# A change to a kernel

A Trainium2 kernel in Tile. Each change is traced through the code before it is run; then its result is given, and at the end why.

## The inputs

From the reference program:

~~~python
kernel_name = 'mk_flamingo_gated_d4_seqx_r8_0dbdb7'
~~~

The reference program's inputs, by name, type and shape:

~~~text
x: float32 [2, 256, 256]
ctx_2048: float32 [2, 512, 256]
mask_BxS2_bk0: bool [2, 512]
g_xattn: float32 [4]
g_ffn: float32 [4]
L0_ffn_W_up: float32 [1024, 256]
L0_ffn_W_gate: float32 [1024, 256]
L0_ffn_W_down: float32 [256, 1024]
L1_xattn_Wq: float32 [256, 2048]
L1_xattn_Wk: float32 [256, 2048]
L1_xattn_Wv: float32 [256, 2048]
L1_xattn_Wo: float32 [2048, 256]
L1_ffn_w_gate_up: float32 [2048, 256]
L1_ffn_w_down: float32 [256, 1024]
L2_xattn_Wq: float32 [256, 256]
L2_xattn_Wg: float32 [256, 256]
L2_xattn_bg: float32 [256]
L2_xattn_Wkv: float32 [512, 256]
L2_xattn_Wo: float32 [256, 256]
L2_ffn_router_w: float32 [256, 8]
L2_ffn_gate_w: float32 [8, 256, 512]
L2_ffn_up_w: float32 [8, 256, 512]
L2_ffn_down_w: float32 [8, 512, 256]
L3_ffn_router: float32 [256, 8]
L3_ffn_w_up_gate: float32 [8, 256, 352]
L3_ffn_w_down: float32 [8, 176, 256]
L3_ffn_shared_w_up_gate: float32 [256, 1408]
L3_ffn_shared_w_down: float32 [704, 256]
~~~

## The kernel

This version passes the check below. Parts that the changes do not touch are left out, as marked.

~~~python
from collections import deque
from contextlib import ExitStack
from functools import partial
import concourse.bass as bass
import concourse.tile as tile
from concourse import mybir
from concourse.masks import make_identity
from concourse._compat import with_exitstack
F32 = mybir.dt.float32
F32R = mybir.dt.float32r
I32 = mybir.dt.int32
U8 = mybir.dt.uint8
# ... lines 13 to 15 left out
P = 128
NT = 4
D = 256
T = NT * P
B = 2
M = 512
# ... lines 22 to 29 left out
EPS = 2.0 ** -12
# ... lines 31 to 38 left out
def flamingo(ctx: ExitStack, tc: tile.TileContext, a: dict, out: bass.AP):
    nc = tc.nc
    def pool(name, bufs, space=None):
        kw = {} if space is None else {"space": space}
# ... lines 43 to 45 left out
    q2 = pool("q2", Q2)
    q1 = pool("q1", 4)
    small = pool("small", 6)
    ps_acc = pool("ps_acc", 2, bass.MemoryType.PSUM)
    x = const.tile([P, NT, D], F32, name="x")
    nat = pool("nat", 1)
    ctx_nat = nat.tile([P, B, 2, 2 * D], F32, tag="nat", name="ctx_nat")
    turned_ctx = pool("turned_ctx", 1)
    ctxT = turned_ctx.tile([P, B, 2, M], F32, tag="ctxT", name="ctxT")
    graw = const.tile([P, 8], F32, name="graw")
    def load_context(queue, tile, b):
        if tile is not ctxT:
            queue.dma_start(tile[:, b], a["ctx"][b * M : (b + 1) * M, :].rearrange("(h p r) d -> p h (r d)", p=P, r=2))
        else:
            queue.dma_start(ctxT[:, b],
                            a["ctxT"][:, b * M : (b + 1) * M].rearrange("(k p) m -> p k m", p=P))
# ... lines 62 to 65 left out
    load_context(nc.sync, ctxT, 0)
    nc.scalar.dma_start(graw[:, 0:4], a["g_xattn"].partition_broadcast(P))
    nc.scalar.dma_start(graw[:, 4:8], a["g_ffn"].partition_broadcast(P))
    slab = pool("slab", 1)
    def pair(i, name, dtype=F32):
        return slab.tile([P, 2, WCOLS], dtype, tag=f"p{i}", name=name)
# ... lines 72 to 75 left out
    def load_group(g):
        w = pair((0, 1, 2, 0)[g], "w1").rearrange("p s c -> p (s c)")
# ... lines 78 to 80 left out
    w0 = pair(5, "w0")
# ... lines 82 to 84 left out
    load_context(nc.sync, ctxT, 1)
    w0_q = pair(2, "w0_q")
    l0_w.append(load(w0_q[:, 0, :], "l0_down"))
    l1_w = [load_group(0), load_group(1)]
    mask_words = const.tile([P, 2], I32, name="mask_words")
# ... lines 90 to 105 left out
    busy = ps_acc.tile([P, P], F32, tag="acc", name="busy")
    for _ in range(WARM):
        nc.tensor.matmul(busy, lhsT=ones, rhs=ones, start=True, stop=True)
    before = const.tile([P, P], F32R, name="before")
    nc.gpsimd.affine_select(out=before, in_=ones, compare_op=ALU.is_gt, fill=0.0, base=0,
# ... lines 111 to 139 left out
    def behind(i, j, reason):
        tc.add_manual_dep(i.ins, j.ins.name, mybir.DependencyInfo(
            mybir.DependencyClass.NoSync, mybir.DependencyReason.DATA), reason=reason)
    turn = [0]
    def evict(dst, src):
        turn[0] ^= 1
        if turn[0]:
            nc.vector.tensor_copy(dst, src)
        else:
            nc.scalar.copy(dst, src)
    pending = deque()
    def later(fn, lag=2):
        pending.append(fn)
# ... lines 153 to 157 left out
    line, pool_line, pe_line = [], [], []
    def inline(i, line=line):
        if line:
            if line[-1] is not None:
                behind(i, line[-1], "in the order of the text")
            line[:] = [i]
# ... lines 164 to 175 left out
    def norm_tiles(take, xn=None):
        ready = 0 if xn is None else NT
        if xn is None:
            xn = q4.tile([P, NT, D], F32, tag="q4", name="xn")
        for n in range(NT):
# ... lines 181 to 183 left out
            for k in range(2):
                inline(nc.tensor.transpose(tr[:, k, :], xn[:, n, k * P : (k + 1) * P], ident), pe_line)
# ... lines 186 to 189 left out
    def batch(t, k, ts=slice(0, T)):
        return t[:, ts.start // 256 : ts.stop // 256, k, :]
    def normed_T(keep=False):
        xT = q4.tile([P, B, 2, 256], F32, tag="q4", name="xT")
        xn = norm_tiles(lambda n, tr: nc.scalar.copy(tokens(xT, n), tr))
# ... lines 195 to 201 left out
    def mm(shape=None):
        return ps_mm.tile(shape or [P, 512], F32, tag="mm", name="mm")
    def chain(dst, pairs):
        for i, (lhsT, rhs) in enumerate(pairs):
            inline(nc.tensor.matmul(dst, lhsT=lhsT, rhs=rhs, start=(i == 0), stop=(i == len(pairs) - 1)), pe_line)
    def add_to_x(n, acc, scalar, cols=slice(0, D)):
        return inline(nc.vector.scalar_tensor_tensor(x[:, n, cols], acc, scalar, x[:, n, cols], ALU.mult, ALU.add))
    def softmax_rows(scores, total):
        nmax = small.tile([P, 1], F32, tag="nmax", name="nmax")
        nc.vector.reduce_max(nmax, scores, axis=AX.X, negate=True)
        pr = q2.tile([P, M], F32, tag="q2", name="prob")
# ... lines 213 to 215 left out
    def load_table(fn, last, why):
        t = small.tile([P, 1], F32, tag="warm", name="warm", bufs=1)
        behind(nc.scalar.activation(t, eps_ln, fn), last, why)
    def hidden(xT, chunks, act_w, lin_w, hT, both_w=None, pause=lambda ci, b: False):
        ps = {}
        for ci, (off, sz), ts in by_batch(chunks):
            if sz == 64:
                p = mm()
                chain(p, [(both_w(k), batch(xT, k)) for k in range(2)])
                s = q2.tile([P, T], F32, tag="q2", name="silu")
# ... lines 226 to 228 left out
            if ci not in ps:
                ps[ci] = mm(), mm()
            pa, pb = ps[ci]
            for w, p in ((act_w, pa), (lin_w, pb)):
                chain(p[:sz, ts], [(w(k, off, sz), batch(xT, k, ts)) for k in range(2)])
            if ts.stop == T:
                s = q2.tile([P, T], F32, tag="q2", name="silu")
                silus[:] = [nc.scalar.activation(s[:sz, :], pa[:sz, :], AF.Silu)]
                nc.vector.tensor_mul(hT[ci // 2][:sz, ci % 2, :], s[:sz, :], pb[:sz, :])
            if pause(ci, ts.stop // T):
# ... lines 239 to 241 left out
    def down(hT, chunks, w, scalar, tiles=range(NT)):
        for n in tiles:
            acc = ps_acc.tile([P, D], F32, tag="acc", name="acc")
            chain(acc, [(hT[ci // 2][hidden_rows(sz), ci % 2, n * P : (n + 1) * P], w(ci, hidden_rows(sz)))
                        for ci, (_, sz) in enumerate(chunks)])
            add_to_x(n, acc, scalar(n))
    signs, scales, bounds, parts = [], [], [], []
    def ternary_sum(w):
        part = small.tile([P, 1], F32, tag="tq", name="tq_part")
        inline(nc.vector.tensor_reduce(part, w, AX.X, ALU.add, apply_absolute_value=True))
        parts.append(part)
    def ternary_total(tot, w):
        return nc.tensor.matmul(tot, lhsT=ones, rhs=parts[w], start=True, stop=True)
    def ternary_scale(tot):
# ... lines 256 to 259 left out
        scales.append(sc[:, 0:1])
        bounds.append(sc)
    below = deque()
    def ternary_below(w):
        for i in range(2):
# ... lines 265 to 267 left out
            below.append((wi, sc, t))
    def ternary_signs():
        for _ in range(2):
            wi, sc, t = below.popleft()
            signs.append(q4.tile([P, 1024], F32R, tag="q4", name="signs"))
            inline(nc.vector.scalar_tensor_tensor(signs[-1], wi, sc[:, 1:2], t, ALU.is_gt, ALU.subtract))
    def halves(hi, lo, v):
        top = q2.tile([P, T], F32, tag="q2", name="top")
        nc.vector.tensor_scalar(top.bitcast(I32), v.bitcast(I32), -4096, None, ALU.bitwise_and)
        nc.scalar.copy(hi, top)
# ... lines 278 to 284 left out
    vo = pair(3, "vo").rearrange("p s (x h i c) -> p s x h i c", x=4, i=2, c=32)
    ctxT_rows = ctxT.rearrange("p b k (i r) -> p b k i r", r=2)
    line.append(None)
# ... lines 288 to 301 left out
    for n in range(2):
# ... lines 303 to 308 left out
        stats.append((mv[:, 0:1], rstd))
# ... lines 310 to 312 left out
    pool_line.append(last_const)
    load_table(AF.Exp, root, "one table after the other")
# ... lines 315 to 323 left out
    def in_turn(i):
        if pe_last:
            behind(i, pe_last[-1], "in turn, as each change of tiling drains the array")
        pe_last[:] = [i]
    def l0_scores(n, i, half):
        b, hf = n // 2, n % 2
        ps = [ps_l0.tile([P, 2, D], F32, tag="s0", name="s0") for _ in range(4)]
# ... lines 331 to 336 left out
        es = [q2.tile([P, 2, D], F32, tag="q2", name="e0") for _ in range(4)]
        for j in range(4):
            exps.append(nc.scalar.activation(es[j], ps[j], AF.Exp))
# ... lines 340 to 354 left out
    def l0_exchange(mixed, scale=False, end=False):
        p = ps_acc.tile([P, 2, D], F32, tag="acc", name="den") if end else ps_l0.tile([P, 2, D], F32, tag="s0", name="den")
# ... lines 357 to 361 left out
    def l0_finish(n, den, mixed):
        r = q1.tile([P, D], F32, tag="q1", name="r0")
        inline(nc.vector.reciprocal(r, den))
        sums.append(mixed[:, 1, :])
# ... lines 366 to 369 left out
    mixed, acc, es, stats, sums = {}, {}, {}, {}, []
    for s in range(18):
        n = s // 4
        if s < 16:
            es[s] = l0_scores(n, s // 2 % 2, s % 2)
        if 1 <= s <= 16:
            m, i, half = (s - 1) // 4, (s - 1) // 2 % 2, (s - 1) % 2
            if half == 0:
                acc[m, i] = ps_acc.tile([P, D], F32, tag="acc", name="acc")
            l0_values(m, i, half, es.pop(s - 1), acc[m, i])
        if s == 0:
            ternary_sum(l0_w[0])
            ternary_sum(l0_w[1])
        if s == 3:
            behind(nc.scalar.activation(tg, graw, AF.Tanh), exps[-5], "with the table of exponentials")
            p = ps_l0.tile([P, 2, D], F32, tag="s0", name="tot")
            for w in range(2):
                in_turn(ternary_total(p[:, w, 0:1], w))
            for w in range(2):
                ternary_scale(p[:, w, 0:1])
            ternary_below(0)
            value_columns(1)
            queries([2, 3], rest)
        if s % 4 == 2 and s < 16:
            mixed[n] = q2.tile([P, 2, D], F32, tag="q2", name="mixed")
            l0_join(0, acc[n, 0], mixed[n])
            if n == 0:
                rest = [norm_stats(m) for m in (2, 3)]
            else:
                ternary_signs()
        if s % 4 == 0 and s:
            l0_join(1, acc[n - 1, 1], mixed[n - 1])
            if n > 1:
                norm_apply(n - 2, xn0, stats[n - 2])
        if s % 4 == 1 and s > 1:
            den = l0_exchange(mixed[n - 1], n == 2, n == 4)
            r = l0_finish(n - 1, den, mixed[n - 1])
            stats[n - 1] = norm_stats(n - 1)
            if n == 1:
                ternary_sum(l0_w[2])
            if n < 3:
                ternary_below(n)
# ... lines 412 to 418 stand in the diff
    ps_mm = pool("ps_mm", 4, bass.MemoryType.PSUM)
    ps_tr = pool("ps_tr", 2, bass.MemoryType.PSUM)
    HD = 128
    def l1_values_tile(g):
        return pair(4 + g % 2, "v1").rearrange("p s (m c) -> p (s m) c", m=4)
    def whole_values(v, mt):
        p = mm()
# ... lines 426 to 446 stand in the diff
        nc.gpsimd.tensor_sub(dst[1], src, t)
        nc.vector.scalar_tensor_tensor(dst[2], dst[1].bitcast(F32), -1.0 / EPS, t, ALU.mult, ALU.add)
    def three(same, cross, left, right):
        for k in range(2):
            for i in range(2):
                inline(nc.tensor.matmul(same, lhsT=left(i, k), rhs=right(i, k), start=(k == 0 and i == 0), stop=(k == 1 and i == 1)), pe_line)
        for k in range(2):
            inline(nc.tensor.matmul(cross, lhsT=left(2, k), rhs=right(2, k), start=(k == 0), stop=(k == 1)), pe_line)
    def joined(dst, same, cross, scale=1.0):
        nc.scalar.mul(dst, cross, -EPS * scale)
        return inline(nc.vector.scalar_tensor_tensor(dst, same, (1.0 + EPS) * scale, dst, ALU.mult, ALU.add))
    def parted(dst, left, right):
        same, cross = mm(), mm()
        three(same, cross, left, right)
        joined(dst, same, cross)
    def head_parts(h, i, w=None):
        if w is None:
            w = q4.tile([P, 3, 2, HD], F32R, tag="q4", name="h_parts")
        t = q2.tile([P, 2, HD], F32, tag="q2", name="h_top")
        weight_parts([w[:, j] for j in range(3)], l1_w[h // 4][i][:, :, (h % 4) * HD : (h % 4 + 1) * HD], t)
        return w
    def wide_parts(w, src, k):
        t = q2.tile([P, 512], F32, tag="q2", name="w_top")
        weight_parts([x[:, k, :] for x in w], src[:, k, :], t)
    def value_tiles():
        return [q4.tile([P, 2, 512], F32R, tag="q4", name="v_parts") for _ in range(3)]
    def keys_half(kT, w, b):
        parted(kT[:, b * M : (b + 1) * M], lambda i, k: w[:, i, k, :], lambda i, k: ctx_parts[i][:, b, k, :])
    def context_tile(mt):
        return lambda i, k: ctx_parts[i][:, mt // 4, k, mt % 4 * P : (mt % 4 + 1) * P]
    def values_tile(v, w, mt):
        parted(v[:, mt, :], context_tile(mt), lambda i, k: w[i][:, k, :])
    def transposed(pr, dst, view=None):
        tr = ps_tr.tile([P, 4, P], F32, tag="tr", name="tr")
        for c in range(4):
            inline(nc.tensor.transpose(tr[:, c, :], pr[:, c * P : (c + 1) * P] if view is None else view(pr, c), ident), pe_line)
        evict(dst, tr)
    def dense_ffn(layer, xT, act, lin, dn, pause):
        aw = act.rearrange("p (k e) -> p k e", k=2)
        lw = lin.rearrange("p (k e) -> p k e", k=2)
        dw = dn.rearrange("p (c d) -> p c d", d=D)
        hT = [q4.tile([P, 2, T], F32, tag="q4", name="hT") for _ in range(4)]
        for _ in hidden(xT, FCH, lambda k, o, s: aw[:, k, o : o + s], lambda k, o, s: lw[:, k, o : o + s], hT, pause=pause):
            pass
        down(hT, FCH, lambda c, s: dw[:, c, :], lambda n: gf(layer))
    def ternary_ffn():
        xs = [q4.tile([P, B, 2, 256], F32R, tag="q4", name="xs") for _ in range(2)]
        def split(n, tr):
            top = q1.tile([P, 2, P], F32, tag="q1", name="topx")
# ... lines 496 to 502 stand in the diff
                inline(nc.tensor.transpose(tr[:, k, :], xn0[:, n, k * P : (k + 1) * P], ident), pe_line)
# ... lines 504 to 510 stand in the diff
        outs = [ps_acc.tile([P, T], F32, tag="acc", name="outT") for _ in range(2)]
        def l0_down(c, h):
            w = signs[4 + c // 4].rearrange("p (c d) -> p c d", d=D)[:, c % 4, :]
            for dh in range(2):
                for i in range(2):
                    nc.tensor.matmul(outs[dh], lhsT=w[:, dh * P : (dh + 1) * P], rhs=h[:, i, :],
                                     start=(c == 0 and i == 0), stop=(c == 7 and i == 1))
# ... lines 518 to 534 stand in the diff
                nc.vector.tensor_mul(s, s, ps[c][1])
                h = q4.tile([P, 2, T], F32R, tag="q4", name="hT")
                halves(h[:, 0, :], h[:, 1, :], s)
                later(lambda c=c, h=h: l0_down(c, h), 1)
        flush()
        for dh in range(2):
            p = outs[dh]
            o = q2.tile([P, T], F32, tag="q2", name="o0")
            nc.scalar.copy(o, p)
            tr = ps_tr.tile([P, NT, P], F32, tag="tr", name="tr")
            for n in range(NT):
# ... lines 546 to 551 stand in the diff
        p = mm()
# ... lines 553 to 559 stand in the diff
        whole_keys(0, b)
    xT = q4.tile([P, B, 2, 256], F32, tag="q4", name="xT")
    def turned_x(n, tr):
        nc.scalar.copy(tokens(xT, n), tr)
        if n == 1:
            whole_keys(1, 0)
    norm_tiles(turned_x)
    whole_keys(1, 1)
    def l1_scores(b, qT, kT):
        cols = slice(b * 256, (b + 1) * 256)
        es = []
        for half in range(2):
            s = mm([P, 2, D])
            for k in range(2):
                c = b * M + (2 * half + k) * P
                chain(s[:, k, :], [(kT[:, c : c + P], qT[:, cols])])
            e = q2.tile([P, 2, D], F32, tag="q2", name="e1")
            nc.scalar.activation(e, s, AF.Exp)
            es.append(e)
        t = q2.tile([P, 2, D], F32, tag="q2", name="t1")
        nc.vector.tensor_add(t, es[0], es[1])
        total = q1.tile([P, D], F32, tag="q1", name="total1")
        nc.vector.tensor_add(total, t[:, 0, :], t[:, 1, :])
        return es, total
    def l1_attend(b, hl, v, es, oT):
        acc = ps_acc.tile([P, D], F32, tag="acc", name="acc")
        chain(acc, [(v[:, b * 4 + c, hl * HD : (hl + 1) * HD], es[c // 2][:, c % 2, :]) for c in range(4)])
        nc.scalar.copy(oT[:, b * 256 : (b + 1) * 256], acc)
    def l1_sums(totals):
        den = ps_acc.tile([P, D], F32, tag="acc", name="den1")
        for j, t in enumerate(totals):
            inline(nc.tensor.matmul(den[32 * j : 32 * j + 32, :], lhsT=ones[:, 0:32], rhs=t, start=True, stop=True), pe_line)
        d = q2.tile([P, D], F32, tag="q2", name="d1")
        rows = 32 * len(totals)
        nc.scalar.copy(d[0:rows, :], den[0:rows, :])
        return d
    def l1_scales(sums, part):
        r, g = (small.tile(list(sums.shape), F32, tag=f"{nm}{sums.shape[2]}", name=nm, bufs=2) for nm in ("rsum", "gsum"))
        inline(nc.vector.reciprocal(r, sums))
        inline(nc.vector.tensor_scalar_mul(g, r, gx(1)))
        for t, v in ((all_t, sums), (all_r, r)):
            nc.gpsimd.tensor_add(t[:, 0:part], t[:, 0:part], v.rearrange("p i j -> p (i j)"))
        return g
    def l1_turned(d, groups=4):
        tr = ps_acc.tile([P, 2, P], F32, tag="acc", name="tr1")
        rows = 32 * groups
        for i in range(2):
            inline(nc.tensor.transpose(tr[:, i, 0:rows], d[0:rows, i * P : (i + 1) * P], ident[0:rows, 0:rows]), pe_line)
        sums = small.tile([P, 2, groups], F32, tag=f"sum{groups}", name="sum1", bufs=2)
        nc.scalar.copy(sums, tr[:, :, 0:rows:32])
        return l1_scales(sums, 2 * groups)
    def l1_out(h, oT, tiles=range(NT), tile=lambda: ps_acc.tile([P, 2, D], F32, tag="acc", name="acc")):
# ... lines 612 to 617 left out
        def add(g, n, j=None):
            j = 2 * (h % 2) + n // 2 if j is None else j
# ... lines 620 to 622 left out
    def l1_done(h):
        if h == 3:
            l1_w.append(load_group(3))
        if h == 7:
            w = pair(1, "ffn1")
            ffn1.extend([load(w[:, 0, :], "l1_gate"), load(w[:, 1, :], "l1_up")])
        if h == 11:
            w = pair(2, "ffn1_l2")
            ffn1.extend([load(w[:, 0, :], "l1_down"), load(w[:, 1, :], "l2_attn")])
# ... lines 632 to 636 left out
    def query(h):
        qT = q2.tile([P, T], F32, tag="q2", name="qT")
# ... lines 639 to 643 left out
        same, cross = (ps_tr.tile([P, T], F32, tag="tr", name="q1") for _ in range(2))
# ... lines 645 to 649 left out
    held = w_values = q_next = None
# ... lines 651 to 653 left out
    def parts_of_x(b):
        src = xT[:, b].rearrange("p k t -> p (k t)")
        hi, rest, diff = (t[:, b].rearrange("p k t -> p (k t)") for t in x_parts)
        top, low = (q2.tile([P, 512], F32, tag="q2", name=nm) for nm in ("x_top", "x_low"))
        cut(top, src)
        nc.scalar.copy(hi, top)
        nc.gpsimd.tensor_sub(low, src, top)
        nc.scalar.mul(rest, low, 1.0 / EPS)
        nc.vector.tensor_sub(diff, top, rest.bitcast(F32))
    for h in range(16):
        g, hl = h // 4, h % 4
        v = v_next if hl == 0 else v
        kT = keys.pop(h)
        oTs[h] = q2.tile([P, T], F32, tag="q2", name="oT")
        if hl == 0 and g < 3:
            v_next = l1_values_tile(g + 1)
        ahead = h + 1 in w_keys
        if ahead:
            keys[h + 1] = q4.tile([P, B * M], F32, tag="q4", name="kT")
        for b in range(B):
# ... lines 674 to 689 left out
            if h == 0:
                if b == 0:
                    x_two = turned_ctx.tile([P, 2, B, 2, 256], F32R, tag="ctxT", name="x_two")
# ... lines 693 to 707 left out
            if hl and g < 3:
                n = 2 * (hl - 1) + b
                for mt in ([n], [4, 5], [6, 7])[max(0, n - 3)]:
                    values_tile(v_next, w_values, mt)
        qT = q_next
    for t in (line, pool_line):
        t.append(None)
    on_tr = lambda: ps_tr.tile([P, 2, D], F32, tag="tr", name="wo1")
    on_mm = partial(mm, [P, 2, D])
# ... lines 717 to 721 left out
    den = ps_acc.tile([P, 2, 1], F32, tag="acc", name="den1")
# ... lines 723 to 732 left out
    nc.scalar.copy(sums, den)
# ... lines 734 to 741 left out
    ctx_nat = nat.tile([P, B, 2, 2 * D], F32, tag="nat", name="ctx_nat3")
    ctxT = turned_ctx.tile([P, B, 2, M], F32, tag="ctxT", name="ctxT2")
    for b in range(B):
        load_context(nc.sync, ctxT, b)
    gu2_tiles = {i: pair(i, "gu2") for i in (0, 3, 4, 5)}
# ... lines 747 to 753 left out
    iota_i = q4.tile([P, SL + 1], I32, tag="q4", name="iota_i")
# ... lines 755 to 757 left out
    own_i = small.tile([P, QUADS], I32, tag="own_i", name="own_i", bufs=1)
# ... lines 759 to 772 left out
    ids = small.tile([P, 2 * NT], I32, tag="ids", name="ids", bufs=1)
# ... lines 774 to 777 left out
    def negatives(z):
        t = q2.tile(list(z.shape), F32, tag="q2", name="fm")
# ... lines 780 to 782 left out
    def positives(dst, z, t):
        inline(nc.vector.scalar_tensor_tensor(dst, z, 0.0, t, ALU.max, ALU.add))
    def early_products(mt):
        same, cross = (ps_acc.tile([P, 512], F32, tag="acc", name="kv2") for _ in range(2))
        three(same, cross, context_tile(mt), lambda i, k: w_kv2[i][:, k, :])
        return same, cross
    def early_keys2(mt, same, cross):
        z = q2.tile([P, D], F32, tag="q2", name="z2")
        joined(z, same[:, 0:D], cross[:, 0:D])
        joined(v2[0][:, mt, :, 0:P], *(p[:, D : 2 * D].rearrange("p (k e) -> p k e", k=2) for p in (same, cross)))
        positives(k2[0][:, mt, :], z, negatives(z))
    xT = q4.tile([P, B, 2, 256], F32, tag="q4", name="xT")
    def turned1(n):
        tr = ps_tr.tile([P, 2, P], F32, tag="tr", name="tr")
        for k in range(2):
            inline(nc.tensor.transpose(tr[:, k, :], xn[:, n, k * P : (k + 1) * P], ident), pe_line)
        nc.scalar.copy(tokens(xT, n), tr)
    def pause1(ci, b):
# ... lines 801 to 804 left out
        if (ci, b) == (1, 1):
            for t in (line, pool_line, pe_line):
# ... lines 807 to 815 left out
    def load_dn2(i):
        t = pair(i, "dn2")
        for k in range(2):
            e = len(dn2)
            nc.sync.dma_start(t[:, k, :].rearrange("p (e c) -> p e c", e=2), a["l2_dn_all"][e : e + 2].rearrange("e p c -> p e c"))
            dn2.extend(t[:, k, :].rearrange("p (e c) -> p e c", e=2)[:, i, :] for i in range(2))
    load_dn2(1)
    zero = q2.tile([P, D + 1], F32, tag="q2", name="zero")
    nc.gpsimd.memset(zero, 0.0)
    nc.gpsimd.iota(zero[:, D : D + 1].bitcast(I32), pattern=[[0, 1]], base=4096, channel_multiplier=0)
# ... lines 826 to 831 left out
    load_table(AF.Exp, silus[0], "the table of exponentials with tanh")
    half_bg = small.tile([P, 2], F32, tag="half_bg", name="half_bg", bufs=1)
    behind(nc.gpsimd.tensor_scalar_mul(half_bg, bg, 0.5), l0_pool, "its data come late")
    k2.append(q4.tile([P, 4, D], F32, tag="q4", name="k2"))
    for _ in range(2):
        v2.append(q4.tile([P, 3, 2, P + 1], F32, tag="q4", name="v2"))
        nc.gpsimd.memset(v2[-1][:, :, :, P : P + 1], 1.0)
    kv = q2.tile([P, B, 2, P], F32, tag="q2", name="kv")
    ks = small.tile([P, B, 2, 8], F32, tag="ks2", name="ks2", bufs=1)
    for t in (line, pe_line):
        t.append(None)
    def keys2(mt):
        p = mm()
        chain(p, [(ctxT[:, mt // 4, k, mt % 4 * P : (mt % 4 + 1) * P], wkv2[:, k, :]) for k in range(2)])
        nc.scalar.copy(v2[mt // 3][:, mt % 3, :, 0:P], p[:, D : 2 * D].rearrange("p (k e) -> p k e", k=2))
        return k2[mt // 4][:, mt % 4, :], p[:, 0:D]
    def whole_keys2(mt):
        dst, z = keys2(mt)
        positives(dst, z, negatives(z))
    def products2(w, b):
        p = mm([P, 2, 256])
# ... lines 853 to 861 left out
    def summary2(b):
        for dh in range(2):
            p = ps_acc.tile([P, D], F32, tag="acc", name="acc")
# ... lines 865 to 870 left out
    def sums2(b):
        den = ps_acc.tile([P, 2, 2, 8], F32, tag="acc", name="den2")
# ... lines 873 to 875 left out
        num = mm([P, 2, 256])
# ... lines 877 to 881 left out
        wide_r = q2.tile([P, 2, 16, 16], F32, tag="q2", name="wide_r")
        nc.scalar.copy(wide_r, r.unsqueeze(3).to_broadcast([P, 2, 16, 16]))
# ... lines 884 to 888 left out
    def spread2(wide_r):
        rs = ps_tr.tile([P, 2, 2, P], F32, tag="tr", name="tr")
        for i in range(2):
            for dh in range(2):
                inline(nc.tensor.transpose(rs[:, i, dh, :], wide_r[:, i, dh * P : (dh + 1) * P], ident), pe_line)
# ... lines 894 to 898 left out
    def out2(n):
        acc = ps_tr.tile([P, D], F32, tag="tr", name="acc") if n == 3 else ps_acc.tile([P, D], F32, tag="acc", name="acc")
# ... lines 901 to 912 left out
    norm_tiles(lambda n, tr: nc.scalar.copy(tokens(xT, n), tr), xn)
    qry2 = q4.tile([P, B, 2, 256], F32, tag="q4", name="qry2")
    zs = [products2(wq2, b) for b in range(B)]
    ts = [negatives(z) for z in zs]
    for b in range(B):
        positives(qry2[:, b], zs[b], ts[b])
# ... lines 919 to 938 left out
    def logits2(n):
        tr = ps_tr.tile([P, 2, P], F32, tag="tr", name="tr")
        for k in range(2):
            inline(nc.tensor.transpose(tr[:, k, :], xn[:, n, k * P : (k + 1) * P], ident), pe_line)
        nc.scalar.copy(tokens(xT, n), tr)
# ... lines 944 to 946 left out
    def halves2(n):
        top = q1.tile([P, D], F32, tag="q1", name="topx")
        inline(nc.vector.tensor_scalar(top.bitcast(I32), xn[:, n, :].bitcast(I32), -4096, None, ALU.bitwise_and))
        nc.scalar.copy(xh[:, n, :], top)
# ... lines 951 to 953 left out
    def wide(t, tiles=NT):
        return t.unsqueeze(2).to_broadcast([P, tiles, E])
    def places(place, first, hot, s):
        n = s.start
        terms = [(s, ones_r, first[:, s]), (s, before, hot[:, s])]
# ... lines 959 to 961 left out
        for i, (to, lhsT, rhs) in enumerate(terms):
            inline(nc.tensor.matmul(place[:, to, :], lhsT=lhsT, rhs=rhs, start=(i == 0), stop=(i == len(terms) - 1)), pe_line)
# ... lines 964 to 977 left out
    def there2(n, cols, slot, dst):
        inline(nc.vector.tensor_scalar(dst[:, cols], iota[:, cols.start + 1 : cols.stop + 1], slot[:, n : n + 1], None, ALU.is_equal))
    def gather2(dst, k, cols, tiles=range(NT)):
        for n in tiles:
            for h in (xh, xl):
                inline(nc.tensor.matmul(dst, lhsT=h[:, n, k * P : (k + 1) * P], rhs=there[n][:, cols],
                                        start=(n == 0 and h is xh), stop=(n == NT - 1 and h is xl)), pe_line)
# ... lines 985 to 989 left out
    lgt = mm([P, NT, E])
# ... lines 991 to 997 left out
    place = ps_acc.tile([P, NT, E], F32, tag="acc", name="acc")
# ... lines 999 to 1001 left out
    there = [q4.tile([P, SL], F32R, tag="q4", name="there") for _ in range(NT)]
# ... lines 1003 to 1005 left out
    xs_p = mm(), mm()
# ... lines 1007 to 1009 left out
    for n in (2, 3):
        out2(n)
        stats2.append(norm_stats(n))
    gather_first(1)
    counts = ps_acc.tile([P, 512], F32, tag="acc", name="acc")
    def busy(cols):
        inline(nc.tensor.matmul(counts[:, P : P + cols], lhsT=ident, rhs=iota[:, 0:cols], start=True, stop=True), pe_line)
    busy(384)
    turned = []
    for n in (2, 3):
        norm_apply(n, xn, stats2[n - 2])
        turned.append(logits2(n))
# ... lines 1022 to 1029 left out
    load_table(AF.Silu, last, "the feed-forward's table")
# ... lines 1031 to 1048 left out
    nb, end = etile(), etile()
# ... lines 1050 to 1056 left out
    inline(nc.vector.reduce_sum(end, cum, axis=AX.X))
    inline(nc.vector.tensor_sub(nb, end, nb))
# ... lines 1059 to 1063 left out
    slot = rtile((P, NT))
    inline(nc.vector.reduce_sum(slot, t, axis=AX.X))
# ... lines 1066 to 1068 left out
    inline(nc.vector.tensor_tensor(ended, end.unsqueeze(1).to_broadcast([P, 8, E]),
# ... lines 1070 to 1072 left out
    owner_i = small.tile([P, E], I32, tag="owner_i", name="owner_i", bufs=1)
    inline(nc.vector.tensor_scalar(owner_i, owner, float(E - 1), None, ALU.min))
    _, owners = nc.values_load_multi_w_load_instructions(
        owner_i[0:1, :], engines=[mybir.EngineType.SP], min_val=0, max_val=E - 1,
        skip_runtime_bounds_check_because="a count, cut at 7")
    xsT = [q4.tile([P, SL], F32, tag="q4", name="xsT") for _ in range(2)]
    for k in range(2):
        nc.scalar.copy(xsT[k][:, first], xs_p[k])
    diag = q2.tile([P, NT, P], F32R, tag="q2", name="diag")
    inline(nc.vector.tensor_tensor(diag, ident.unsqueeze(1).to_broadcast([P, NT, P]),
                                   slot.unsqueeze(2).to_broadcast([P, NT, P]), ALU.mult))
    inline(nc.vector.tensor_scalar(fit2, end[:, E - 1 : E], 8.0, None, ALU.is_le))
# ... lines 1085 to 1100 left out
    line.clear()
    row = q2.tile([P, T], F32, tag="q2", name="row")
    def second_rows():
        p = mm([P, 2, SL - 512])
        for k in range(2):
            gather2(p[:, k, :], k, second)
        for k in range(2):
            nc.scalar.copy(xsT[k][:, second], p[:, k, :])
        p = mm()
        chain(p, [(ones_r, diag.rearrange("p n t -> p (n t)"))])
        nc.scalar.copy(row, p)
    def home(q, j):
        return 2 * q + j // 2 if q < 4 else 4 * (q - 4) + j
    def l2_up(q):
        pa, pb = mm(), mm()
        for w, ps in ((0, pa), (1, pb)):
            for k in range(2):
                for j in range(4):
                    inline(nc.tensor.matmul(ps[j * BLK : (j + 1) * BLK, :],
                                            lhsT=xsT[k][:, (4 * q + j) * BLK : (4 * q + j + 1) * BLK],
                                            rhs=gu2[home(q, j)][:, w * 1024 + k * 512 : w * 1024 + (k + 1) * 512], start=(k == 0), stop=(k == 1)), pe_line)
# ... lines 1122 to 1124 left out
        s = q2.tile([P, T], F32, tag="q2", name="silu")
        nc.scalar.activation(s, pa, AF.Silu)
        h = q2.tile([P, T], F32, tag="q2", name="h2")
        nc.vector.tensor_mul(h, s, pb)
        return h
    def l2_turn(h):
        hT = q2.tile([P, 4, P], F32, tag="q2", name="hT2")
        transposed(h, hT)
        return hT
    def l2_down(q, hT):
        acc = ps_tr.tile([P, D], F32, tag="tr", name="acc2")
        for c in range(4):
            for j in range(4):
                inline(nc.tensor.matmul(acc[j * BLK : (j + 1) * BLK, :], lhsT=hT[:, c, j * BLK : (j + 1) * BLK],
                                        rhs=dn2[home(q, j)][:, c * D : (c + 1) * D], start=(c == 0), stop=(c == 3)), pe_line)
# ... lines 1140 to 1144 left out
        nc.vector.tensor_scalar(top.bitcast(I32), acc.bitcast(I32), -4096, None, ALU.bitwise_and)
        o = q2.tile([P, 2, D], F32R, tag="q2", name="o2")
        nc.scalar.copy(o[:, 0, :], top)
        nc.vector.tensor_sub(o[:, 1, :], acc, top)
        return o
    def l2_mask(q):
        back = q2.tile([P, T], F32R, tag="q2", name="back")
        nc.vector.tensor_scalar(back, row, own[:, q : q + 1], None, ALU.is_equal)
        return back
    def l2_back(q, o, back, y):
        for n in range(NT):
            for i in range(2):
                inline(nc.tensor.matmul(y[n // 2][:, n % 2, :], lhsT=back[:, n * P : (n + 1) * P], rhs=o[:, i, :],
                                        start=(q == 0 and n % 2 == 0 and i == 0),
                                        stop=(q == QUADS - 1 and n % 2 == 1 and i == 1)), pe_line)
    y = [ps_acc.tile([P, 2, D], F32, tag="acc", name="y2") for _ in range(2)]
    hTs, os, backs = {}, {}, {}
    for q in range(QUADS + 2):
# ... lines 1163 to 1169 left out
        if q == 4:
            w = pair(0, "sh3")
            sh = [load(w[:, k, :], f"l3_sh{k}") for k in range(2)]
            w = pair(3, "gu3")
            gu3 = [load(w[:, k, :], f"l3_gu{k}") for k in range(2)]
        if q == 5:
            w = pair(4, "gu3")
            gu3 += [load(w[:, k, :], f"l3_gu{2 + k}") for k in range(2)]
            w = pair(5, "dn3")
# ... lines 1179 to 1183 left out
    pe_line.clear()
    late = pair(1, "late").rearrange("p s c -> p (s c)")
# ... lines 1186 to 1191 left out
    behind(nc.gpsimd.tensor_copy(named, mask_u8), l0_pool, "its data come late")
# ... lines 1193 to 1198 left out
    for t in (line, pe_line):
        t.append(None)
    xn = q4.tile([P, NT, D], F32, tag="q4", name="xn")
    xT = q4.tile([P, B, 2, 256], F32, tag="q4", name="xT")
    ctxT_rows3 = ctxT.rearrange("p b k (h i r) -> p b k h i r", h=2, r=2)
# ... lines 1204 to 1207 left out
    def l3_turned(n):
        tr = ps_tr.tile([P, 2, P], F32, tag="tr", name="tr")
        for k in range(2):
            inline(nc.tensor.transpose(tr[:, k, :], xn[:, n, k * P : (k + 1) * P], ident), pe_line)
        nc.scalar.copy(tokens(xT, n), tr)
    def l3_scores(b, ps, ts, halves=(0, 1)):
        for hf in halves:
            for r in range(2):
                chain(ps[hf][:, r, ts], [(ctxT_rows3[:, b, k, hf, :, r], xT[:, b, k, ts]) for k in range(2)])
    def l3_exps(b, ps):
        es = []
        for hf in range(2):
            e = q2.tile([P, 2, D], F32, tag="q2", name="e3")
            for r in range(2):
                exps[:] = [nc.scalar.activation(e[:, r, :], ps[hf][:, r, :], AF.Exp, bias=fill[:, 2 * b + hf, r : r + 1], scale=1.0 / 16.0)]
            es.append(e)
        t = q2.tile([P, 2, D], F32, tag="q2", name="t3")
# ... lines 1225 to 1227 left out
    def l3_sums(b, t):
# ... lines 1229 to 1231 left out
        d, r = (small.tile([P, 2], F32, tag="d3", name="d3", bufs=4) for _ in range(2))
# ... lines 1233 to 1239 left out
    def l3_values(n, es, g):
        acc = ps_acc.tile([P, D], F32, tag="acc", name="acc")
# ... lines 1242 to 1244 left out
    ps3 = [[mm([P, 2, D]) for _ in range(2)] for _ in range(B)]
# ... lines 1246 to 1264 left out
    nc.gpsimd.tensor_copy(ext_all.bitcast(I32)[:, :, D], ids)
    xT = q4.tile([P, B, 2, 256], F32, tag="q4", name="xT")
    def l3_rows(n):
        inline(nc.vector.tensor_scalar(ext[2 * n][:, 0:D], x[:, n, :], *stats3[n], ALU.subtract, ALU.mult))
        nc.scalar.copy(ext[2 * n + 1][:, 0:D], ext[2 * n][:, 0:D])
    def l3_turned2(n):
        tr = ps_tr.tile([P, 2, P], F32, tag="tr", name="tr")
        for k in range(2):
            inline(nc.tensor.transpose(tr[:, k, :], ext[2 * n][:, k * P : (k + 1) * P], ident), pe_line)
        nc.scalar.copy(tokens(xT, n), tr)
# ... lines 1275 to 1291 left out
    lgt = ps_acc.tile([P, NT, E], F32, tag="acc", name="acc")
# ... lines 1293 to 1295 left out
    hS = [q4.tile([P, 2, T], F32, tag="q4", name="hS") for _ in range(3)]
# ... lines 1297 to 1301 left out
    goes = const.tile([P, 2, NT], I32, name="goes")
    slot3 = const.tile([P, 2, NT], F32, name="slot3")
    place = ps_acc.tile([P, NT, E], F32, tag="acc", name="acc")
# ... lines 1305 to 1315 left out
    def scatter(table, index, rows, bound, sent):
# ... lines 1317 to 1320 left out
        sent.append(i)
    def after_all(read, sent):
        for i in sent:
            tc.add_manual_dep(read.ins, i.ins.name, mybir.DependencyInfo(mybir.DependencyClass.Sync, mybir.DependencyReason.DATA),
                              reason="rows of every scatter are read")
    def send3(s):
        full, t = (small.tile([P, 2, E], F32, tag="full3", name="full3", bufs=4) for _ in range(2))
# ... lines 1328 to 1364 left out
    line.clear()
    for _ in shared:
# ... lines 1367 to 1372 left out
    def shared_down(n):
        acc = ps_acc.tile([P, D], F32, tag="acc", name="acc")
        chain(acc, [(hS[c // 2][:, c % 2, n * P : (n + 1) * P], shd[:, c, :]) for c in range(6)])
        return acc
    xgT = pair(2, "xgT")[:, :, 0 : E * CAP]
    xg_rows = xg.rearrange("(g r p) d -> g p r d", p=P, r=2)
    slots = []
    for g in range(5):
        t = q4.tile([P, 2, D + 1], F32, tag="q4", name="xg_sb")
        after_all(nc.sync.dma_start(t, xg_rows[g]), sent)
        slots.append(t)
    def l3_slots(g):
        t = slots[g]
        tr = ps_tr.tile([P, 4, P], F32, tag="tr", name="tr")
        for k in range(2):
            for r in range(2):
                inline(nc.tensor.transpose(tr[:, 2 * k + r, :], t[:, r, k * P : (k + 1) * P], ident), pe_line)
        evict(xgT[:, :, g * 2 * P : (g + 1) * 2 * P], tr.rearrange("p (k r) s -> p k (r s)", k=2))
    def l3_up(q):
        p = mm([P, 2, ICH])
        for k in range(2):
            for j in range(4):
                e = (4 * q + j) * BLK // CAP
                gu = gu3[e // 2].rearrange("p (e k i) -> p e k i", e=2, k=2)[:, e % 2, k]
                inline(nc.tensor.matmul(p[j * BLK : (j + 1) * BLK].rearrange("p w i -> p (w i)"),
                                         lhsT=xgT[:, k, (4 * q + j) * BLK : (4 * q + j + 1) * BLK], rhs=gu,
                                        start=(k == 0), stop=(k == 1)), pe_line)
        s = q2.tile([P, ICH], F32, tag="q2", name="silu3")
# ... lines 1401 to 1403 left out
    def l3_turn(h):
        tr = ps_tr.tile([88, 2, P], F32, tag="tr", name="tr")
        for c in range(2):
            inline(nc.tensor.transpose(tr[:, c, :], h[:, c * 88 : (c + 1) * 88], ident), pe_line)
        hT = q2.tile([88, 2, P], F32, tag="q2", name="hT3")
        evict(hT, tr)
        return hT
    def l3_down(q, hT):
        acc = ps_acc.tile([P, D], F32, tag="acc", name="acc")
        for c in range(2):
            for j in range(4):
                e = (4 * q + j) * BLK // CAP
                dw = dn3[e // 4].rearrange("p (e c d) -> p e c d", e=4, d=D)[:, e % 4, c, :]
                inline(nc.tensor.matmul(acc[j * BLK : (j + 1) * BLK, :], lhsT=hT[:, c, j * BLK : (j + 1) * BLK], rhs=dw,
                                        start=(c == 0), stop=(c == 1)), pe_line)
        o = q1.tile([P, D], F32, tag="q1", name="o3")
        evict(o, acc)
        scatter(yg, slots[q // 2][:, q % 2, D : D + 1].bitcast(I32), o, 2 * T - 1, returned)
    off = small.tile([P, 2], F32, tag="off", name="off", bufs=1)
    behind(nc.vector.tensor_reduce(off[:, 0:1], all_t, AX.X, ALU.max), routed, "not among the routing")
    nc.vector.reciprocal(off[:, 0:1], off[:, 0:1])
    behind(nc.vector.tensor_reduce(off[:, 1:2], all_r, AX.X, ALU.max), routed, "not among the routing")
# ... lines 1426 to 1430 left out
    good = ps_acc.tile([P, D], F32, tag="acc", name="good")
    inline(nc.tensor.matmul(good[:, 0:1], lhsT=ones, rhs=off[:, 0:1], start=True, stop=True), pe_line)
    bad = small.tile([P, 1], I32, tag="bad", name="bad", bufs=1)
# ... lines 1434 to 1456 left out
    line.append(None)
    accs = [shared_down(n) for n in range(2)]
    rows = []
    for n in range(NT):
        o = q2.tile([P, 2, D], F32, tag="q2", name="o3g")
        read = (nc.sync, nc.scalar)[n % 2].dma_start(o, yg[n * 2 * P : (n + 1) * 2 * P, :].rearrange("(p k) d -> p k d", k=2))
        after_all(read, returned)
        rows.append(o)
# ... lines 1465 to 1485 left out
def general(ctx: ExitStack, tc: tile.TileContext, a: dict, out: bass.AP):
    nc = tc.nc
    def pool(name, bufs, space=None):
# ... lines 1489 to 1496 left out
    ps_mm = pool("ps_mm", 4, bass.MemoryType.PSUM)
    ps_tr = pool("ps_tr", 2, bass.MemoryType.PSUM)
    ps_acc = pool("ps_acc", 2, bass.MemoryType.PSUM)
# ... lines 1500 to 1506 left out
    ctxT = const.tile([P, 2, B * M], F32, name="ctxT")
# ... lines 1508 to 1528 left out
    tiles, finished = {}, set()
    def load_more():
        while len(tiles) < len(order):
# ... lines 1532 to 1534 left out
            nm = order[k]
# ... lines 1536 to 1558 left out
    before = const.tile([P, P], F32, name="before")
# ... lines 1560 to 1621 left out
    def mm(shape=None):
        return ps_mm.tile(shape or [P, 512], F32, tag="mm", name="mm")
# ... lines 1624 to 1626 left out
    def add_to_x(n, acc, scalar, cols=slice(0, D)):
# ... lines 1628 to 1644 left out
            acc = ps_acc.tile([P, D], F32, tag="acc", name="acc")
# ... lines 1646 to 1658 left out
    def transposed(pr, dst, view=None):
# ... lines 1660 to 1700 left out
            acc = ps_acc.tile([P, D], F32, tag="acc", name="acc")
# ... lines 1702 to 1721 left out
        for mt in range(8):
# ... lines 1723 to 1735 left out
    v_next = l1_values_of(0)
# ... lines 1737 to 1749 left out
        acc = ps_acc.tile([P, D], F32, tag="acc", name="acc")
# ... lines 1751 to 1755 left out
            acc = ps_acc.tile([P, D], F32, tag="acc", name="acc")
# ... lines 1757 to 1762 left out
    for g in range(4):
        v, oTs = v_next, []
        for hl in range(4):
# ... lines 1766 to 1781 left out
            if hl == 1 and g < 3:
                v_next = l1_values_of(g + 1)
# ... lines 1784 to 1800 left out
    for mt in range(8):
# ... lines 1802 to 1809 left out
            p = ps_acc.tile([P, D], F32, tag="acc", name="acc")
# ... lines 1811 to 1817 left out
    q2 = work.tile([P, 2, T], F32, tag="kT", name="q2")
# ... lines 1819 to 1839 left out
        acc = ps_acc.tile([P, D], F32, tag="acc", name="acc")
# ... lines 1841 to 1844 left out
        p = ps_acc.tile([P, NT, E], F32, tag="acc", name="acc")
# ... lines 1846 to 1908 left out
        acc = ps_acc.tile([P, D], F32, tag="acc", name="acc")
# ... lines 1910 to 1938 left out
    place = ps_acc.tile([P, NT, E], F32, tag="acc", name="acc")
# ... lines 1940 to 2001 left out
        for i, nm in enumerate("qkv"):
# ... lines 2003 to 2024 left out
~~~

## The check

Each version is built for the chip and then run in the instruction-level simulator with its race detector on. The run must end, and the outputs must be finite and agree with the reference within bounds. A version can fail by a data race, a semaphore race, a deadlock, NaN or inf, wrong values, a read of memory that it has not written, or a refusal by the build. The simulator fills memory that was never written with NaN and refuses most reads of bytes that still belong to an earlier tile. Tile gives a tile its slot at its first write; tiles of one tag take their slots in the order in which the code first writes them, while other ready work may be reordered; a deadlock over slots is found when the kernel is built.

## Change 1, to the kernel above

~~~diff
--- before.py
+++ after.py
@@ -412,7 +412,6 @@
             inline(nc.gpsimd.tensor_add(all_t, all_t, sums.pop(0)), pool_line)
             l0_pool = inline(nc.gpsimd.tensor_add(all_r, all_r, r), pool_line)
     norm_apply(3, xn0, stats[3])
-    l0_vector = line[-1]
     line.clear()
     pool_line.clear()
     l0_psum.close()
@@ -426,21 +425,24 @@
         chain(p, [(ctxT[:, mt // 4, k, mt % 4 * P : (mt % 4 + 1) * P], l1_w[0][2][:, k, :]) for k in range(2)])
         nc.scalar.copy(v[:, mt, :], p)
     v_next = l1_values_tile(0)
-    for mt in range(5):
-        whole_values(v_next, mt)
+    pe_line.append(None)
+    whole_values(v_next, 0)
     def cut(dst, src):
-        return nc.vector.tensor_scalar(dst.bitcast(I32), src.bitcast(I32), -4096, None, ALU.bitwise_and)
+        nc.vector.tensor_scalar(dst.bitcast(I32), src.bitcast(I32), -4096, None, ALU.bitwise_and)
     ctx_top = nat.tile([P, B, 2, M], F32R, tag="nat", name="ctx_top")
     ctx_rest = pair(3, "ctx_rest", F32R).rearrange("p i (b k m) -> p i b k m", b=B, k=2)
     ctx_parts = [ctx_top, ctx_rest[:, 0], ctx_rest[:, 1]]
-    def context_parts(b, k):
-        src = ctxT[:, b, k, :]
-        t, l = (q2.tile([P, M], F32, tag="q2", name=nm) for nm in ("c_top", "c_low"))
-        behind(cut(t, src), l0_vector, "not among the end of the attention before")
-        nc.scalar.copy(ctx_top[:, b, k, :], t)
-        nc.gpsimd.tensor_sub(l, src, t)
-        nc.scalar.mul(ctx_rest[:, 0, b, k, :], l, 1.0 / EPS)
-        nc.vector.tensor_sub(ctx_rest[:, 1, b, k, :], t, ctx_rest[:, 0, b, k, :].bitcast(F32))
+    def context_parts():
+        w = pair(5, "ctx_w").rearrange("p i (b k m) -> p i b k m", b=B, k=2)
+        for b in range(B):
+            for k in range(2):
+                src = ctxT[:, b, k, :]
+                t, l = (w[:, i, b, k, :] for i in range(2))
+                cut(t, src)
+                nc.scalar.copy(ctx_top[:, b, k, :], t)
+                nc.gpsimd.tensor_sub(l, src, t)
+                nc.scalar.mul(ctx_rest[:, 0, b, k, :], l, 1.0 / EPS)
+                nc.vector.tensor_sub(ctx_rest[:, 1, b, k, :], t, ctx_rest[:, 0, b, k, :].bitcast(F32))
     def weight_parts(dst, src, t):
         cut(t, src)
         nc.scalar.copy(dst[0], t)
@@ -496,7 +498,6 @@
             nc.vector.tensor_scalar(top.bitcast(I32), tr.bitcast(I32), -4096, None, ALU.bitwise_and)
             nc.scalar.copy(tokens(xs[0], n), top)
             nc.vector.tensor_sub(tokens(xs[1], n), tr, top)
-        pe_line.append(None)
         def turned0(n):
             tr = ps_tr.tile([P, 2, P], F32, tag="tr", name="tr")
             for k in range(2):
@@ -504,7 +505,9 @@
             split(n, tr)
         for n in range(2):
             turned0(n)
-        whole_values(v_next, 5)
+        for mt in range(1, 4):
+            whole_values(v_next, mt)
+        turned0(2)
         s2 = small.tile([P, 1], F32, tag="s2", name="s2", bufs=1)
         nc.vector.tensor_mul(s2, scales[1], scales[2])
         nc.vector.tensor_mul(s2, s2, gf(0))
@@ -518,17 +521,14 @@
         ps = {}
         for c, _, ts in by_batch(FCH):
             if (c, ts.start) == (0, 256):
-                for b in range(B):
-                    for k in range(2):
-                        context_parts(b, k)
-            if (c, ts.stop) == (1, T):
+                turned0(3)
+                whole_values(v_next, 4)
+            if c == 2:
                 pe_line.clear()
             if c not in ps:
                 ps[c] = mm(), mm()
             for w, p in zip((0, 2), ps[c]):
                 chain(p[:, ts], [(signs[w + k][:, c * P : (c + 1) * P], batch(h, k, ts)) for k in range(2) for h in xs])
-            if ts.stop == 256:
-                turned0(2 + c)
             if ts.stop == T:
                 s = q2.tile([P, T], F32, tag="q2", name="silu")
                 nc.scalar.activation(s, ps[c][0], AF.Silu, scale=scales[0])
@@ -546,6 +546,7 @@
                 nc.tensor.transpose(tr[:, n, :], o[:, n * P : (n + 1) * P], ident)
             cols = x[:, :, dh * P : (dh + 1) * P]
             nc.vector.scalar_tensor_tensor(cols, tr, s2, cols, ALU.mult, ALU.add)
+    context_parts()
     ternary_ffn()
     l1_w.append(load_group(2))
     def whole_keys(h, b):
@@ -553,7 +554,7 @@
         chain(p, [(l1_w[0][1][:, k, h * HD : (h + 1) * HD], ctxT[:, b, k, :]) for k in range(2)])
         nc.scalar.copy(keys[h][:, b * M : (b + 1) * M], p)
     pe_line.append(None)
-    for mt in (6, 7):
+    for mt in (5, 6, 7):
         whole_values(v_next, mt)
     keys = {h: q4.tile([P, B * M], F32, tag="q4", name="kT") for h in range(2)}
     for b in range(B):
~~~

### Trace

1. Hunks in order.
 - Hunk 1: drops `l0_vector = line[-1]`.
 - Hunk 2: starts `pe_line` earlier with `pe_line.append(None)`, issues only `whole_values(v_next, 0)` there, makes `cut` return nothing, and turns `context_parts` into one loop whose scratch is `pair(5, "ctx_w")` (slab tag p5) in place of two q2 tiles.
 - Hunk 3: drops the `pe_line.append(None)` in `ternary_ffn`.
 - Hunk 4: replaces `whole_values(v_next, 5)` by value tiles 1 to 3 and `turned0(2)`. Tags: mm and tr.
 - Hunk 5: at `(c, ts.start) == (0, 256)` issues `turned0(3)` and `whole_values(v_next, 4)`, clears `pe_line` at `c == 2`, and drops `turned0(2 + c)`.
 - Hunk 6: calls `context_parts()` before `ternary_ffn()`.
 - Hunk 7: value tiles 5, 6, 7 after the feed-forward.

2. Names. `l0_vector` was used in the old `behind(cut(t, src), l0_vector, ...)`, which is removed with it. The value returned by `cut` was used only there among the printed lines; `weight_parts` and `parts_of_x` ignore it. Uses in left-out lines cannot be judged.

3. Value tiles. Trips are 0, then 1, 2, 3, then 4, then 5, 6, 7. All eight `v[:, mt, :]` are written once, before the `for h in range(16)` loop reads `v`. Coverage is complete.

4. Tag p5. Does `ctx_w` take bytes still wanted by `w0`? The ternary weights are last read through `below`: `ternary_below(0)` at s=3, (1) at s=5, (2) at s=9, and `ternary_signs` at s=6, 10, 14 empties the six entries. Everything from that tag is thus read earlier in the text than `ctx_w`. The next p5 tile is `l1_values_tile(1)`, first written when `values_tile(v_next, ...)` runs with `hl` of at least 1, after the last read of `ctx_w`. Size: `[P, 2, WCOLS]` rearranged with b=2, k=2, the same form as `ctx_rest`, so m is M. Tile orders the releases; no fault in this place.

5. Operands of `context_parts`. The GpSimd `tensor_sub(l, src, t)` reads SBUF `ctxT` and `ctx_w`, and no PSUM is involved. `t` is written by `cut` before `nc.scalar.copy` and the subtraction read it, and `l` is written before `nc.scalar.mul` reads it. `ctx_top` and `ctx_rest` are complete long before `three` reads them.

6. How does `by_batch(FCH)` order its trips? Its body is left out, but the passing code pins it. There, `if ts.stop == 256: turned0(2 + c)` is the only issue of tiles 2 and 3, and `xn0` has `NT` = 4 tiles. So exactly c=0 and c=1 have a first half. A trip with `ts.start` of 256 reads tokens 256 to 511 of `xs`, which tiles 2 and 3 write. Since that version passes, both must come earlier in the text than `(0, 256)`. The order is therefore (0, first), (1, first), (0, second), (1, second), and later chunks afterwards.

7. `xs` under the new order. `turned0(0)`, (1) and (2) precede the loop and `turned0(3)` precedes the second half of c=0. The first halves read tiles 0 and 1 only. Every read of `xs` is covered.

8. State of `pe_line`. `inline` links an instruction to `line[-1]` whenever the list is non-empty, and `line[:] = [i]` keeps it non-empty. After `pe_line.append(None)` the first `whole_values` matmul begins the line, and `chain` always passes `pe_line`. The next clear is `if c == 2: pe_line.clear()`. The old clear at `(1, T)` also came after the early matmuls, but no value tile was issued between the halves. So the PE text order is a hard order through (1, second): value 0, turn 0, turn 1, values 1 to 3, turn 2, (0, first), (1, first), turn 3, value 4, (0, second), (1, second).

9. Slots of tag mm, `ps_mm = pool("ps_mm", 4, ...)`, one bank each. Values 0 to 3 take four slots, and each is freed by `nc.scalar.copy(v[:, mt, :], p)`, which needs no later PE work. At (0, first), `ps[0] = mm(), mm()` takes two slots. At (1, first), `ps[1] = mm(), mm()` takes the other two. All four are now held by the two pairs.

10. Can any of the four be freed before value 4? Their readers stand under `if ts.stop == T:`, the Silu on `ps[c][0]` and `nc.vector.tensor_mul(s, s, ps[c][1])`. Also `chain(p[:, ts], ...)` for the second half still has to write each tile. So `ps[0]` lives until (0, second) has run, and `ps[1]` until (1, second).

11. Value 4 at `(0, 256)`: `p = mm()` inside `whole_values` is a fifth tile of the tag, and its first write is the first matmul of its `chain`. That matmul waits for a release of a `ps[0]` or `ps[1]` tile. The release waits for (0, second). The first matmul of (0, second) is placed by `behind(i, line[-1], ...)` after value 4's last matmul. The wait closes on itself: value 4, then a slot, then (0, second), then value 4.

12. Could reordering escape it? The edges from `tc.add_manual_dep` bind the PE order, so the second half cannot be hoisted. Issuing value 4 ahead of `ps[1]` is excluded by the same line and by the order of first writes within the tag. Would a clear rescue it? The `c == 2` test fires only after (1, second). Would the `turned0(3)` tile matter? It takes tag tr with 2 slots, freed by `split`, and is not part of the cycle.

13. The passing loop issued no `mm()` between the halves other than `ps[0]` and `ps[1]`, so its four slots were exactly enough. The remaining hunk moves `context_parts()` ahead of the feed-forward: it touches no PE instruction and no PSUM.

14. Weighing. The scratch move to p5 and the value coverage hold on the printed lines. The fifth mm tile inside a forced PE order is certain on every schedule, and the slot allocation at build is where it would be met first. The forecast is a deadlock over PSUM slots found when the kernel is built.

Verdict before the run: it deadlocks (chance of passing: 5 in 100).

### Result

The version deadlocked.

~~~text
DeadlockException: Deadlock detected!
Tile w1_1834 (needed by I-1835, InstDMACopy from kernel.py::78) is waiting for a slot of tag 'p0' of pool 'slab' (bufs=1); all of that tag's slots are held by w1_99.
Tile ffn1_2346 (needed by I-2347, InstDMACopy from kernel.py::74) is waiting for a slot of tag 'p1' of pool 'slab' (bufs=1); all of that tag's slots are held by w1_101.
Tile ffn1_l2_2845 (needed by I-2846, InstDMACopy from kernel.py::74) is waiting for a slot of tag 'p2' of pool 'slab' (bufs=1); all of that tag's slots are held by w1_1123.
Tile gu2_3156 (needed by I-3163, InstDMACopy from kernel.py::750) is waiting for a slot of tag 'p3' of pool 'slab' (bufs=1); all of that tag's slots are held by ctx_rest_842.
Tile ctx_nat3_3151 (needed by I-3167, InstDMACopy from kernel.py::58) is waiting for a slot of tag 'nat' of pool 'nat' (bufs=1); all of that tag's slots are held by ctx_top_841.
Tile mm_931 (needed by I-932, InstMatmult from kernel.py::206) is waiting for a slot of tag 'mm' (without tag= or offset=, a tile's tag is its name) of pool 'ps_mm' (bufs=4); all of that tag's slots are held by mm_904, mm_905, mm_914, mm_915.
If the tiles on a line above must be live at the same time, raise bufs= for their tag or give some of them another tag.
  line 2020, in kernel: with tile.TileContext(nc) as tc:
~~~

## Trying a fix

Step 11 found it. `mm_931` is value tile 4's PSUM tile, and its first matmul is I-932; `mm_904`, `mm_905`, `mm_914` and `mm_915` are the two pairs of steps 9 and 10. The five other tiles merely wait behind that cycle. Value 4 must precede both pairs.

~~~diff
--- before.py
+++ after.py
@@ -506,5 +506,5 @@
         for n in range(2):
             turned0(n)
-        for mt in range(1, 4):
+        for mt in range(1, 5):
             whole_values(v_next, mt)
         turned0(2)
@@ -523,5 +523,4 @@
             if (c, ts.start) == (0, 256):
                 turned0(3)
-                whole_values(v_next, 4)
             if c == 2:
                 pe_line.clear()
~~~

Value 4 now waits only for the copy of value 0, which needs no later matmul. Between the halves no tile of tag mm remains except the two pairs, so four slots suffice. Tiles 0 to 7 are still each written once. The remaining risk is a fault the deadlock hid, around `ctx_w` in p5 or the hoisted `context_parts()`; their printed orders look sound, so a pass is likely. Chance of passing: 88 in 100.

The patched version passed the check.

The run confirms that tile 4 between the halves was the fault; the patched version was not run on a chip. The patch cures it, giving up only tile 4's place there. "Value 4 must precede both pairs" is false: the loop `for mt in (5, 6, 7):` could also take it. "Value 4 now waits only for the copy of value 0" omits its `pe_line` edge behind value 3. No second place shows this slip.

## Why change 1 failed

When all slots of a tag are held, a new tile's first write waits for a release, and the forced order may not put the work that every such release needs behind the instruction that waits. The rule comes from the slot count of `ps_mm` and from the edges that `inline` adds. In the passing kernel values 0 to 5 were issued before the pairs and 6 and 7 after the loop, so nothing of the tag came between the halves.

On a chip. The build stops while the instructions are being ordered, so no program exists and nothing reaches a chip.

The trace in hindsight. Steps 9 to 12 decided it: the slot count, the readers under `if ts.stop == T:` and the forced order hold. Step 8 is false in one clause: `inline` links "whenever the list is non-empty". The code also requires `if line[-1] is not None`, so the instruction after `append(None)` gets no edge; the order from there on is as traced. Step 6 inferred the left-out body of `by_batch` from where `turned0(2 + c)` stood, and the holders in the message, two whole pairs, bear it out. Step 2 left open uses of `l0_vector` in unseen lines; the patched version passes with the same removal, which settles it. It also passes with the scratch in p5 and with `context_parts()` ahead of the feed-forward, as steps 4 and 13 expected.

To carry over. When a tile of a shared tag is moved to a place where other tiles of that tag stay live, such as between the halves of this loop, count the live tiles against the tag's slots. If they are all held, check whether at least one of them can be released without work that the forced order places behind the instruction that needs the slot.
